# A change to a kernel

A Trainium2 kernel in raw Bass for eight cores. Each change is traced through the code before it is run; then its result is given, and at the end why.

## The inputs

From the reference program:

~~~python
kernel_name = 'mk_recurrent_d2_jaxref_1024_e987e1'
~~~

The reference program's inputs, by name, type and shape, before any split over the cores:

~~~text
L0_attn_x: float32 [8, 2048, 1024]
L0_attn_W1: float32 [1024, 4096]
L0_attn_b1: float32 [4096]
L0_attn_W2: float32 [1024, 1024]
L0_attn_b2: float32 [1024]
L0_attn_gamma: float32 [1024]
L0_attn_beta: float32 [1024]
L0_ffn_routing_token: float32 [1024]
L0_ffn_gamma_l: float32 [1024]
L0_ffn_w1_l: float32 [512, 1024]
L0_ffn_b1_l: float32 [512]
L0_ffn_w2_l: float32 [1024, 512]
L0_ffn_b2_l: float32 [1024]
L0_ffn_gamma_h: float32 [1024]
L0_ffn_w1_h: float32 [4096, 1024]
L0_ffn_b1_h: float32 [4096]
L0_ffn_w2_h: float32 [1024, 4096]
L0_ffn_b2_h: float32 [1024]
L1_attn_Wq: float32 [1024, 1024]
L1_attn_bq: float32 [1024]
L1_attn_Wk: float32 [1024, 1024]
L1_attn_bk: float32 [1024]
L1_attn_Wv: float32 [1024, 1024]
L1_attn_bv: float32 [1024]
L1_ffn_w1_w: float32 [4096, 1024]
L1_ffn_w1_s: float32 [4096]
L1_ffn_w2_w: float32 [4096, 1024]
L1_ffn_w2_s: float32 [4096]
L1_ffn_h1_w: float32 [4096, 4096]
L1_ffn_h1_s: float32 [4096]
L1_ffn_h2_w: float32 [4096, 4096]
L1_ffn_h2_s: float32 [4096]
L1_ffn_w3_w: float32 [1024, 4096]
L1_ffn_w3_s: float32 [1024]
~~~

## The kernel

This version passes the check below. Parts that the changes do not touch are left out, as marked.

~~~python
import numpy as np
import ml_dtypes
from contextlib import ExitStack
import concourse.bass as bass
import concourse.mybir as mybir
from concourse.bass_utils import run_bass_kernel_spmd
F32 = mybir.dt.float32
BF16 = mybir.dt.bfloat16
I32 = mybir.dt.int32
AF = mybir.ActivationFunctionType
AX = mybir.AxisListType
OP = mybir.AluOpType
T = 2048
D = 1024
NCH = 8
NTT = 16
# ... lines 17 to 24 left out
def build_program():
    nc = bass.Bass("TRN2", target_bir_lowering=False)
    dtn = lambda n, s, d, k: nc.dram_tensor(n, s, d, kind=k).ap()
    xtok = dtn("xtok", [T, D], F32, "ExternalInput")
# ... lines 29 to 49 left out
    xrsp = internal("xrsp", [T, D], BF16)
# ... lines 51 to 56 left out
    sgsp = internal("sgsp", [D, T], BF16).rearrange("(c p) t -> p c t", p=128)
# ... lines 58 to 74 left out
    def big(name, kb, shape, dt):
        return at(name, 7.25 + kb, shape, dt)
    psP = es.enter_context(nc.psum_tensor("psP", [128, 8, 512], F32))
    def pb(b):
        return psP[:, b, :]
    def pbh(b):
        return psP[:, b, :].bitcast(BF16)
    _streams = {}
    def stream(name):
        if name not in _streams:
            _streams[name] = Ctr(nc, es, name)
        return _streams[name]
    ct = Ctr(nc, es, "ct")
    cs = Ctr(nc, es, "cs")
    cv = Ctr(nc, es, "cv")
    cg = Ctr(nc, es, "cg")
    Q = {"t": [], "s": [], "v": [], "g": [], "y": []}
    def dma(q, st, out, in_):
        st.n += 16
        Q[q].append(lambda e, o=out, i=in_, h=st.h: e.dma_start(out=o, in_=i).then_inc(h, 16))
        return (st, st.n)
    def y_dma(st, out, in_):
        return dma("y", st, out, in_)
# ... lines 98 to 102 left out
    def g_dma(st, out, in_):
        return dma("g", st, out, in_)
    def wt(q, ctr, v):
        if v > 0:
            Q[q].append(lambda e, h=ctr.h, vv=v: e.wait_ge(h, vv))
    def tok(ctr):
        return (ctr, ctr.n)
    def wk(q, *toks):
        for t in toks:
            if t is not None:
                wt(q, t[0], t[1])
    def TN(emit): Q["t"].append(emit)
    def SN(emit): Q["s"].append(emit)
    def VN(emit): Q["v"].append(emit)
    def _inc(q, ctr, emit):
        ctr.n += 1
        Q[q].append(lambda e, f=emit: f(e).then_inc(ctr.h, 1))
        return (ctr, ctr.n)
    def TI(emit): return _inc("t", ct, emit)
    def SI(emit): return _inc("s", cs, emit)
    def VI(emit): return _inc("v", cv, emit)
    def GI(emit): return _inc("g", cg, emit)
    VD = lambda: VN(lambda v: v.drain())
    bank_free = [None] * 8
    ring = list(range(8))
    def hold(b):
        wk("t", bank_free[b])
    def take():
# ... lines 131 to 139 stand in the diff
                  ("gl", 8), ("gh", 8), ("b1l", 4), ("b2l", 8), ("b1h", 32),
                  ("bq", 8), ("bk", 8), ("bv", 8), ("w1s", 32), ("w2s", 32),
                  ("h1s", 32), ("h2s", 32), ("w3s", 8)):
        VC[nm] = _o; _o += k
    VR = {}
    _o = 0
    for nm, k in (("b1", 4096), ("b2h", 1024), ("bv", 1024), ("b2", 1024), ("rt", 1024),
                  ("b2l", 1024), ("tb", 2048)):
        VR[nm] = _o; _o += k
    vrs = lambda nm, a, b: VROW[0:1, VR[nm] + a:VR[nm] + b]
    vcol = small("vcol", [128, 288], F32)
    vcs = lambda nm, j: vcol[:, VC[nm] + j:VC[nm] + j + 1]
# ... lines 152 to 154 left out
    eye_bf = small("eye_bf", [128, 128], BF16)
    hind_bf = small("hind_bf", [128, 128], BF16)
    sel2 = small("sel2", [128, 2, 128], F32)
    bns = [small(f"bns{i}", [128, 12], F32) for i in range(2)]
    mv = small("mv", [128, 16, 2], F32)
    ve = small("ve", [128, 16, 2], F32)
    sd = small("sd", [128, 16, 2], F32)
    c16 = {nm: small("c_" + nm, [128, 16], F32) for nm in
# ... lines 163 to 184 left out
    VI(lambda v: v.tensor_copy(eye_bf[:], eye[:]))
# ... lines 186 to 194 left out
    v2 = [big(f"v2{i}", 72 + 8 * i, [128, NTT, 256], BF16) for i in range(2)]
    pt = [big(f"pt{i}", 88 + 4 * i, [128, 2048], BF16) for i in range(3)]
    b1v_bf = big("b1v_bf", 124, [1, D], BF16)
    au = big("au", 126, [128, NCH, NTT, 130], BF16)
    gl = big("gl", 158.5, [128, 4, T], BF16)
    NX = 6
    xt0 = [big(f"xt0{i}", 100 + 4 * i, [128, D], F32) for i in range(NX)]
    rtb = big("rtb", 88, [128, D], F32)
    sjunk = big("sjunk", 92, [128, D], BF16)
    w1lf = [big(f"w1lf{i}", kb, [128, 4, 512], F32) for i, kb in enumerate((80, 60))]
# ... lines 205 to 218 stand in the diff
        if tt < NTT:
            sl = tt % NX
            if x0_free[sl] is not None:
                wk("y", *x0_free[sl])
            x0_ld[tt] = y_dma(qx0[sl], xt0[sl][:], xtok[tt * 128:(tt + 1) * 128, :])
    for tt in range(4):
        load_x0(tt)
    k_rt = y_dma(stream("qrt"), rtb[:], vrs("rt", 0, 1024).partition_broadcast(128))
    w1lv = w1lT.rearrange("(c p) n -> p c n", p=128)
    qw1l = [stream("qw1l0"), stream("qw1l1")]
    ld_w1l = [y_dma(qw1l[0], w1lf[0][:], w1lv[:, 0:4, :])]
    for tt in range(4, NX):
        load_x0(tt)
    ld_w1l.append(y_dma(qw1l[1], w1lf[1][:], w1lv[:, 4:8, :]))
    wk("g", x0_ld[3])
    ld_wu[0] = g_dma(qwu[0], wuqk[0][:], Wuqk[0, :, :, :])
    ld_wv[0] = g_dma(qwv, wv2[:], Wv2[0, :, :, :])
    ld_b1v = g_dma(stream("qb1v"), b1v_bf[:], vrs("b1", 1024, 2048))
    def fold_w1l(hf):
        wk("v", ld_w1l[hf])
        for c in range(4):
            (VN if c < 3 else VI)(lambda v, c=c, hf=hf: v.tensor_scalar(
                w1l[:, 4 * hf + c, :], w1lf[hf][:, c, :], vcs("gl", 4 * hf + c), None, OP.mult))
        return tok(cv)
    bank_of = {}
    def proj_uqk(p, nm, g, half):
# ... lines 245 to 260 left out
        SI(lambda s, dst=dst, g=g, b=b, bj=bj: s.activation(
            dst[:, g * 512:(g + 1) * 512], pb(b), AF.Silu, bias=vcs("b1", bj)))
        give(b, tok(cs))
        proj_done[(p, nm, g)] = tok(cs)
    def proj_v2(p, tp, t2):
# ... lines 266 to 269 left out
        tt = 2 * tp + t2
        for c in range(NCH):
            TN(lambda t, c=c, tt=tt, t2=t2, b=b: t.matmul(
                pb(b)[:, t2 * 256:(t2 + 1) * 256], xn[:, c, tt * 128:(tt + 1) * 128], wv2[:, c, :],
                start=(c == 0), stop=False))
        (TN if t2 == 0 else TI)(lambda t, t2=t2, b=b, p=p: t.matmul(
# ... lines 276 to 280 left out
        SI(lambda s, tp=tp, b=b, p=p: s.activation(
            v2[(p // 2) % 2][:, 2 * tp:2 * tp + 2, :], pb(b).rearrange("p (t n) -> p t n", t=2), AF.Silu))
        give(b, tok(cs))
        proj_done[(p, "v")] = proj_done[(p + 1, "v")] = tok(cs)
    proj_done = {}
# ... lines 286 to 292 stand in the diff
    k_xr = {}
    R, NM, RQ, RR, NR = (c16[n] for n in ("rstd", "nmr", "rq", "rr", "nmrr"))
    def stats(bl):
        B4 = slice(4 * bl, 4 * bl + 4)
        for tt in range(4 * bl, 4 * bl + 4):
            sl = tt % NX
            bs = bns[tt % 2]
            wk("v", x0_ld[tt])
            VD()
            VN(lambda v, sl=sl, bs=bs: v.bn_stats(bs[:, 0:6], xt0[sl][:, 0:512]))
            VN(lambda v, sl=sl, bs=bs: v.bn_stats(bs[:, 6:12], xt0[sl][:, 512:1024]))
            VD()
            VN(lambda v, tt=tt, bs=bs: v.bn_aggr(mv[:, tt, :], bs[:]))
        VD()
        VN(lambda v, B4=B4: v.tensor_scalar(ve[:, B4, 0], mv[:, B4, 1], 1e-5, None, OP.add))
        VI(lambda v, B4=B4: v.tensor_copy(ve[:, B4, 1], mv[:, B4, 1]))
        wk("s", tok(cv))
        SI(lambda s, B4=B4: s.activation(sd[:, B4, :], ve[:, B4, :], AF.Sqrt))
        wk("v", tok(cs))
        VN(lambda v, B4=B4: v.reciprocal(R[:, B4], sd[:, B4, 0]))
        VD()
        VN(lambda v, B4=B4: v.scalar_tensor_tensor(NM[:, B4], mv[:, B4, 0], -1.0, R[:, B4], OP.mult, OP.mult))
        VN(lambda v, B4=B4: v.tensor_tensor(RQ[:, B4], sd[:, B4, 1], R[:, B4], OP.mult))
        VD()
        VN(lambda v, B4=B4: v.tensor_scalar(RQ[:, B4], RQ[:, B4], 1e-12 / 32.0, None, OP.max))
        VD()
        VN(lambda v, B4=B4: v.reciprocal(RQ[:, B4], RQ[:, B4]))
        VD()
        VN(lambda v, B4=B4: v.tensor_tensor(RR[:, B4], R[:, B4], RQ[:, B4], OP.mult))
        k_st[bl] = VI(lambda v, B4=B4: v.tensor_tensor(NR[:, B4], NM[:, B4], RQ[:, B4], OP.mult))
# ... lines 323 to 328 stand in the diff
            k_n = SI(lambda s, tt=tt, sl=sl, s2=s2: s.activation(
                xnb[s2][:], xt0[sl][:], AF.Identity, bias=c16["nmr"][:, tt:tt + 1],
                scale=c16["rstd"][:, tt:tt + 1]))
        else:
            wk("g", xnb_free[s2])
# ... lines 334 to 350 stand in the diff
            (TN if c < NCH - 1 else TI)(lambda t, c=c, b=b, s2=s2: t.transpose(
                pbh(b)[:, c * 128:(c + 1) * 128], xnb[s2][:, c * 128:(c + 1) * 128], eye_bf[:]))
        xnb_free[s2] = tok(ct)
        wk("v", tok(ct))
        VI(lambda v, tt=tt, b=b: v.tensor_copy(
            xn[:, :, tt * 128:(tt + 1) * 128], pbh(b).rearrange("p (c n) -> p c n", c=NCH)))
        give(b, tok(cv))
        k_xn[tt // 4] = tok(cv)
# ... lines 359 to 367 stand in the diff
        give(b, tok(cs))
        k_xr[tt // 4] = tok(cs)
        wk("v", k_rt)
        VD()
        k_s = VI(lambda v, tt=tt, sl=sl: v.scalar_tensor_tensor(
            sjunk[:], xt0[sl][:], mv[:, tt, 0:1], rtb[:], OP.subtract, OP.mult,
            accum_out=c16["sraw"][:, tt:tt + 1]))
        x0_free[sl] = (k_n, k_r, k_s)
        load_x0(tt + NX)
    def light1(bl, m):
        b = take()
        for c in range(NCH):
            (TN if c < NCH - 1 else TI)(lambda t, c=c, b=b, m=m: t.matmul(
# ... lines 381 to 383 left out
        SI(lambda s, m=m, b=b, bl=bl: s.activation(
            gl[:, m, bl * 512:(bl + 1) * 512], pb(b), AF.Gelu, bias=vcs("b1l", m)))
        give(b, tok(cs))
    stats(0)
    rows = {}
    for tt in range(2):
        rows[tt] = scale_rows(tt)
    for tt in range(4):
# ... lines 392 to 427 left out
    k_phaseA = (tok(ct), tok(cs), tok(cv), tok(cg))
# ... lines 429 to 433 left out
        TI(lambda t, b=b: t.transpose(pb(b)[0:16, 0:128], col, eye[:]))
        wk("v", tok(ct))
        VI(lambda v, b=b: v.tensor_copy(srt[:], pb(b)[0:16, 0:128]))
# ... lines 437 to 439 left out
    def routing():
# ... lines 441 to 474 left out
        for tt in range(NTT):
# ... lines 476 to 490 left out
        row_ops = [
# ... lines 492 to 494 left out
            lambda v: v.tensor_scalar(cell(3), cell(2), -1.0, float(NHEAVY), OP.mult, OP.add),
            lambda v: v.tensor_scalar(erow[:], srow[:], cell(2), None, OP.is_equal),
            lambda v: v.tensor_tensor_scan(jrow[:], erow[:], erow[:], 0.0, OP.add, OP.max),
            lambda v: v.tensor_scalar(jrow[:], jrow[:], cell(3), None, OP.is_le),
            lambda v: v.tensor_tensor(erow[:], erow[:], jrow[:], OP.mult),
            lambda v: v.tensor_scalar(jrow[:], srow[:], cell(2), None, OP.is_lt),
            lambda v: v.tensor_tensor(erow[:], erow[:], jrow[:], OP.add),
            lambda v: v.tensor_tensor_scan(jrow[:], erow[:], erow[:], 0.0, OP.add, OP.max),
            lambda v: v.tensor_tensor(row4[:], row4[:], jrow[:], OP.subtract),
            lambda v: v.scalar_tensor_tensor(jrow[:], jrow[:], -1.0, row4[:], OP.add, OP.subtract),
            lambda v: v.tensor_tensor(jrow[:], jrow[:], erow[:], OP.mult),
            lambda v: v.tensor_tensor(jrow[:], jrow[:], row4[:], OP.add)]
        for i, f in enumerate(row_ops):
            yield (0.3 if i == 3 else 4.5 if i in (5, 10) else 2.5), 0
            VD()
            VN(f)
        yield 2.5, 0
        VD()
        k = VI(lambda v: v.tensor_copy(srow[:].bitcast(I32), jrow[:]))
        wk("y", k)
        k = y_dma(stream("qr8"), dest_d, srow[:].bitcast(I32))
        wk("y", k)
# ... lines 517 to 523 stand in the diff
        qtab = stream("qtab")
        for tt in range(NTT):
            qtab.n += 16
            Q["g"].append(lambda g, tt=tt: g.indirect_dma_start(
                tab_d, bass.IndirectOffsetOnAxis(desti[:, tt:tt + 1], 0), tokid[:, tt:tt + 1], None
                ).then_inc(qtab.h, 16))
# ... lines 530 to 541 stand in the diff
            Q["g"].append(lambda g, st=st: g.indirect_dma_start(
# ... lines 543 to 549 stand in the diff
        yield 0, 16
        for c in range(NCH):
            for hf in range(2):
# ... lines 553 to 558 stand in the diff
    def cast_dram(nm, a, b):
        g_dma(qcast[nm], bdst[nm][a:b, :, :], bsrc[nm][a:b, :, :])
    cast_list = []
    for nm in ("w1", "w2"):
        cast_list += [(nm, i, i + 4) for i in range(0, 32, 4)]
    cast_list += [("h1", i, i + 1) for i in range(32)]
    def cast_next():
        if cast_list:
            wk("g", tok(ct))
            cast_dram(*cast_list.pop(0))
# ... lines 569 to 572 left out
    W2c = big("W2c", 174.5, [128, NCH, D], BF16)
    w2l = big("w2l", 190.5, [128, 4, D], BF16)
# ... lines 575 to 583 left out
        sl = j % 2
        wk("y", k, w2s_free[sl])
        w2_ld[j] = y_dma(qw2[sl], w2s[sl][:], W2d[(j % 8) * 128:(j % 8 + 1) * 128, :])
    def w2_sum(j):
        sl = j % 2
        wk("v", w2_ld[j])
        VD()
        if j == 0:
            VN(lambda v, sl=sl: v.tensor_scalar(accW[:], w2s[sl][:], vcs("gm", 0), None, OP.mult))
            VI(lambda v, sl=sl: v.tensor_scalar(accB[:], w2s[sl][:], vcs("bt", 0), None, OP.mult))
        else:
            VN(lambda v, sl=sl, j=j: v.scalar_tensor_tensor(
                accW[:], w2s[sl][:], vcs("gm", j), accW[:], OP.mult, OP.add))
            VI(lambda v, sl=sl, j=j: v.scalar_tensor_tensor(
                accB[:], w2s[sl][:], vcs("bt", j), accB[:], OP.mult, OP.add))
        w2s_free[sl] = tok(cv)
        w2_load(None)
# ... lines 601 to 603 left out
        TI(lambda t, b=b, f=f: t.matmul(pb(b), ones_f[:], accW[:, f * 512:(f + 1) * 512], start=True, stop=True))
        wk("v", tok(ct))
        VI(lambda v, b=b, f=f: v.tensor_scalar(accW[:, f * 512:(f + 1) * 512], pb(b), 1.0 / D, None, OP.mult))
        give(b, tok(cv))
    k_accW = [None]
# ... lines 609 to 611 left out
        sl = j % 2
# ... lines 613 to 615 left out
        VI(lambda v, sl=sl, c=c: v.scalar_tensor_tensor(
            W2c[:, c, :], w2s[sl][:], vcs("gm", c), accW[:], OP.mult, OP.subtract))
# ... lines 618 to 628 left out
        VI(lambda v, c=c, b=b, hf=hf: v.tensor_scalar(
            xrhT[:, c, hf * 512:(hf + 1) * 512], pbh(b)[:, 0:512], vcs("gh", c), None, OP.mult))
# ... lines 631 to 639 left out
        sl = n % 8
        wk("g", w1h_free[sl])
        w1h_ld[n] = g_dma(qw1h[sl], w1hs[sl][:], w1ht[n, :, :])
    def fills(p):
        out = []
        if p < 7:
# ... lines 646 to 654 left out
            if n % 2 == 0:
# ... lines 656 to 658 left out
                if n + 2 < 8:
                    out.append((0, lambda: load_wv(n + 2)))
            for g in range(NTG):
                for h in range(2):
                    out.append((1, lambda g=g, h=h: proj_uqk(n, "u", g, h)))
        else:
            def begin():
                wk("g", tok(ct), tok(cs), tok(cv))
                for n in range(4):
                    load_w1h(n)
            out.append((1, lambda: None))
            out.append((1, begin))
        return out
    wu_free = {}
    def load_wu(p):
        wk("g", tok(ct))
        ld_wu[p] = g_dma(qwu[p % 2], wuqk[p % 2][:], Wuqk[p, :, :, :])
    def load_wv(p):
        wk("g", tok(ct))
        ld_wv[p // 2] = g_dma(qwv, wv2[:], Wv2[p // 2, :, :, :])
    for b in range(8):
        wk("t", bank_free[b])
    ring[:] = [7]
    bank_free[7] = None
    SETS = (0, 4)
    set_free = [None, None]
    pt_free = [None] * 3
    wk("s", *k_phaseA)
    av_free = [None]
    pend = []
    un = [0]
    def av_unit(u):
        ents, sl, ex = u
        wk("t", ex)
        for i, (p, g, tk) in enumerate(ents):
            if tk == 0:
                wk("t", av_free[0])
            for h in range(2):
                (TI if h == 1 else TN)(lambda t, p=p, tk=tk, sl=sl, i=i, h=h: t.matmul(
# ... lines 698 to 700 left out
                    start=(tk == 0), stop=(tk == NTT - 1), tile_position=(0, 64 * h), skip_group_check=True))
            if tk == NTT - 1:
                wk("v", tok(ct), proj_done[(p, "u", g)])
                VI(lambda v, p=p, g=g: v.scalar_tensor_tensor(
                    au[:, p, 4 * g:4 * g + 4, 0:128], psP[:, 6, :].rearrange("p (t n) -> p t n", t=4), 1.0 / 2048.0,
                    u_p[p % 2][:, g * 512:(g + 1) * 512].rearrange("p (t n) -> p t n", t=4), OP.mult, OP.mult))
# ... lines 707 to 710 left out
        sl = un[0] % 3
# ... lines 712 to 726 left out
        SI(lambda s, sl=sl, n=n, base=base: s.activation(
            pt[sl][:, 0:n * 1024], psP[:, base:base + 2 * n, :], AF.Silu))
# ... lines 729 to 745 left out
    for ui, (which, ents) in enumerate(units):
# ... lines 747 to 756 left out
        while k < len(fl) and done <= tot * (step - 1) / 40.0:
# ... lines 758 to 762 left out
        for d in range(7):
            if 0 <= ui + d - 1 < len(closes) and closes[ui + d - 1]:
                room = UNIT * (d + 1)
                break
        while job is not None:
# ... lines 768 to 772 left out
            elif len(job) > 2 and (not ring or backlog + job[0] > 1.6):
                break
            elif backlog + job[0] > room + 0.6:
                break
            else:
                backlog += job[0]
# ... lines 779 to 791 stand in the diff
    w2hs = [big(f"w2hs{i}", kb, [128, 8, 512], BF16) for i, kb in enumerate((64, 80, 72))]
    c2b = big("c2b", 88, [128, D], F32)
    gjunk = big("gjunk", 92, [128, 128], F32)
# ... lines 795 to 800 stand in the diff
    w2h_ld = {}
    k_B = (tok(ct), tok(cs), tok(cv))
    for q in ("t", "s", "v", "y", "g"):
# ... lines 804 to 806 left out
    k1 = y_dma(stream("qb2h"), b2hl[:], vrs("b2h", 0, 1024).partition_broadcast(128))
    k2 = y_dma(stream("qb2l"), hidt[:], vrs("b2l", 0, 1024).partition_broadcast(128))
    k3 = y_dma(stream("qb2"), c2b[:], vrs("b2", 0, 1024).partition_broadcast(128))
    k_hl = y_dma(stream("qhl"), hrow[NHEAVY:NHEAVY + 1, :], vrs("b2l", 0, 1024))
    def load_w2h(n):
        if n >= 8:
            return
        f, j = n // 4, n % 4
        sl = n % 3
        wk("g", w2h_free[sl])
        w2h_ld[n] = g_dma(qw2h[sl], w2hs[sl][:],
                          w2hr[8 * j:8 * j + 8, :, f * 512:(f + 1) * 512].rearrange("k p n -> p k n"))
    ring[:] = list(range(8))
    for b in range(8):
        bank_free[b] = None
# ... lines 822 to 829 left out
        VN(lambda v, tt=tt, b=b: v.scalar_tensor_tensor(
            gjunk[:], pb(b)[:, 0:128], 1.0 / D, eye[:], OP.mult, OP.mult,
            accum_out=c16["ssq"][:, tt:tt + 1]))
        VI(lambda v, tt=tt, b=b: v.tensor_scalar(
            c16["mu"][:, tt:tt + 1], pb(b)[:, 128:129], 1.0 / D, None, OP.mult))
# ... lines 835 to 837 left out
    for ht in range(32):
        sl = ht % 8
        wk("t", w1h_ld[ht])
        for hf in range(2):
# ... lines 842 to 847 left out
            if ht == 30 and hf == 0:
                wk("s", k_b2)
            gh_ready[ht] = SI(lambda s, ht=ht, b=b, hf=hf: s.activation(
                gh[:, ht, hf * 512:(hf + 1) * 512], pb(b), AF.Gelu, bias=vcs("b1h", ht)))
            give(b, tok(cs))
        w1h_free[sl] = tok(ct)
        load_w1h(ht + 8)
        if ht % 2 == 1:
            gram(ht // 2)
        if ht in (2, 4):
            f = ht // 2 - 1
            b = take()
            TI(lambda t, b=b, f=f: t.matmul(pb(b), ones_f[:], accB[:, f * 512:(f + 1) * 512],
                                            start=True, stop=True))
            wk("v", tok(ct), k3)
            VI(lambda v, b=b, f=f: v.tensor_tensor(
                c2b[:, f * 512:(f + 1) * 512], c2b[:, f * 512:(f + 1) * 512], pb(b), OP.add))
            give(b, tok(cv))
        if ht == 6:
            wk("v", k1, k2)
            k_b2 = VI(lambda v: v.tensor_tensor(b2hl[:], b2hl[:], hidt[:], OP.add))
# ... lines 869 to 876 stand in the diff
    VD()
    VN(lambda v: v.tensor_tensor(c16["ra1"][:], c16["mu"][:], c16["mu"][:], OP.mult))
    VD()
    VN(lambda v: v.tensor_tensor(c16["ssq"][:], c16["ssq"][:], c16["ra1"][:], OP.subtract))
    VD()
    k = VI(lambda v: v.tensor_scalar(c16["ssq"][:], c16["ssq"][:], 1e-5, None, OP.add))
    wk("s", k)
    k = SI(lambda s: s.activation(c16["ra1"][:], c16["ssq"][:], AF.Sqrt))
    wk("v", k)
    k_rsa = VI(lambda v: v.reciprocal(c16["rsa"][:], c16["ra1"][:]))
    for q in ("v", "y"):
        wk(q, tok(ct))
    st_h = [None] * 8
    for f in range(2):
        for j in range(4):
# ... lines 892 to 896 left out
            for st in range(8):
                if j == 0:
                    hold(st)
                for kk in range(8):
                    ht = 8 * j + kk
                    (TI if kk == 7 else TN)(lambda t, st=st, ht=ht, kk=kk, sl=sl: t.matmul(
                        pb(st), gh[:, ht, st * 128:(st + 1) * 128], w2hs[sl][:, kk, :],
                        start=(ht == 0), stop=(ht == 31)))
                if j == 3:
                    wk("v", tok(ct), st_h[st])
                    VD()
                    VI(lambda v, st=st, f=f: v.tensor_tensor(
                        hst[st][:], pb(st), b2hl[:, f * 512:(f + 1) * 512], OP.add))
                    bank_free[st] = tok(cv)
                    wk("y", tok(cv))
# ... lines 912 to 1041 stand in the diff
    xn = xn1
    hA = big("hA", 32, [128, 32, QT2], BF16)
    hB = big("hB", 64, [128, 32, QT2], BF16)
    wsl = [big(f"wsl{i}", 96 + 8 * i, [128, 32, 128], BF16) for i in range(NW)]
# ... lines 1046 to 1055 left out
    v_p2 = [sba(f"v_p2{i}", [128, NTT, 128], BF16) for i in range(3)]
# ... lines 1057 to 1102 left out
        VN(lambda v, w=w, p=p: v.tensor_reduce(
            scq[w][:, p:p + 1], raw[:], axis=AX.X, op=OP.max, apply_absolute_value=True))
        VD()
        VN(lambda v, w=w, p=p: v.tensor_scalar(scq[w][:, p:p + 1], scq[w][:, p:p + 1],
                                               1.0 / 127.0, 1e-8, OP.mult, OP.max))
        VD()
        VN(lambda v, w=w, p=p: v.reciprocal(nrm[:, 15:16], scq[w][:, p:p + 1]))
# ... lines 1110 to 1119 left out
        pb = pbh(b)
# ... lines 1121 to 1127 left out
        VI(lambda v, w=w, o=o, pb=pb: v.tensor_copy(
            wT[w][:, :, o:o + 128], pb.rearrange("p (c n) -> p c n", c=NCH)))
# ... lines 1130 to 1142 left out
        VI(lambda v, w=w, dst=dst, g=g, p=p, b=b, bnm=bnm: v.tensor_scalar(
            dst[:, g * 512:(g + 1) * 512], pb(b), scq[w][:, p:p + 1], vcs(bnm, p),
            OP.mult, OP.add))
# ... lines 1146 to 1169 left out
        sl = j % 2
# ... lines 1171 to 1173 left out
        VI(lambda v, src=src, sl=sl, Gs=Gs: v.tensor_tensor(qsq[sl][:], src[:, Gs], src[:, Gs], OP.mult))
        nsq[j] = tok(cv)
    def norm_mm(p, j):
        sl = j % 2
        b = take()
        wk("t", nsq[j])
        TI(lambda t, sl=sl, b=b: t.matmul(pb(b), hind_bf[:], qsq[sl][:], start=True, stop=True))
        qsq_free[sl] = tok(ct)
        wk("v", tok(ct))
        VI(lambda v, j=j, b=b: v.reduce_max(nrm[:, j:j + 1], pb(b), axis=AX.X))
# ... lines 1184 to 1205 left out
        VI(lambda v, p=p, b=b: v.tensor_scalar(nbias[p % 2][:], pb(b)[:, 0:2], -0.125, None, OP.mult))
# ... lines 1207 to 1214 left out
            def f():
                rdy[(w, pp)] = quant_turn(w, pp)
# ... lines 1217 to 1277 left out
        VI(lambda v, b=b: v.reciprocal(rcb[:], pb(b)))
        give(b, tok(cv))
        VD()
        sl = fin_n[0] % 2
        fin_n[0] += 1
        wk("v", st_ctx[sl])
        VI(lambda v, p=p, sl=sl: v.scalar_tensor_tensor(
            cst2[sl][:], cxf[:], scq["v"][:, p:p + 1], rcb[:], OP.mult, OP.mult))
# ... lines 1286 to 1288 left out
    def attn(p, g, grp):
        n = grp_n[0]
        grp_n[0] += 1
        sl = n % 3
# ... lines 1293 to 1315 left out
        for h in range(2):
            emitter = SN if h == 0 else SI
            emitter(lambda s, p=p, sl=sl, h=h: s.activation(
                pt2[sl][:, h * 1024:(h + 1) * 1024], psP[:, 2 * h:2 * h + 2, :], AF.Exp,
                bias=nbias[p % 2][:, h:h + 1], scale=0.125))
# ... lines 1321 to 1392 left out
        sl = j % CB
# ... lines 1394 to 1401 left out
    def combo(gsrc=None, gtok=None):
# ... lines 1403 to 1405 left out
        sl = j % CB
# ... lines 1407 to 1412 left out
        VN(lambda v, oc=oc, sl=sl, g=g: v.scalar_tensor_tensor(
            cmb["r"][sl][:], cmb["c"][sl][:], vcs("bv", oc), g, OP.add, OP.mult))
        VD()
        VN(lambda v, sl=sl: v.tensor_tensor(cmb["x"][sl][:], cmb["x"][sl][:], cmb["s"][sl][:], OP.add))
        VD()
        VI(lambda v, sl=sl: v.tensor_tensor(cmb["r"][sl][:], cmb["r"][sl][:], cmb["x"][sl][:], OP.add))
        cmb["free"][sl] = tok(cv)
        wk("y", tok(cv))
        y_dma(cmb["st"][sl], yv[:, oc, Qs], cmb["r"][sl][:])
# ... lines 1422 to 1427 left out
    def wide_queue(Qi, nm, j):
        return "y" if Qi == 0 and nm == "h1" and j < NW else "g"
    def load_wide(i, Qi, nm, j):
        q = wide_queue(Qi, nm, j)
        if nm in kept and Qi == 0:
            g_dma(wstreams["g"][i][0], wsl[i][:], bsrc[nm][j, :, :])
            wk("y", tok(wstreams["g"][i][0]))
            ld = tok(wstreams["g"][i][0])
            return ld, y_dma(qkeep[i], bdst[nm][j, :, :], wsl[i][:].rearrange("p k n -> p (k n)"))
        if j == 0:
            for st in (qkeep if nm in kept else [qcast[nm]]):
# ... lines 1439 to 1445 stand in the diff
        t1_free = [None, None]
        for Qi in range(NQ2):
            Qs = slice(Qi * QT2, (Qi + 1) * QT2)
            for tt in range(4 * Qi, 4 * Qi + 4):
                wk("t", xn1_ready.get(tt))
            for h2 in range(16):
# ... lines 1452 to 1454 left out
                for hh in range(2):
                    ht = 2 * h2 + hh
                    dma(q, wstreams[q][i][hh], wsl[i][:, hh * 16:hh * 16 + 8, :], bdst["w1"][ht, :, :])
                    dma(q, wstreams[q][i][hh], wsl[i][:, hh * 16 + 8:hh * 16 + 16, :], bdst["w2"][ht, :, :])
                    ld.append(tok(wstreams[q][i][hh]))
                for hh in range(2):
                    ht = 2 * h2 + hh
                    wk("t", ld[hh])
                    bks = []
                    for m in range(2):
                        b = take()
                        bks.append(b)
                        for c in range(NCH):
                            emitter = TN if c < NCH - 1 else TI
# ... lines 1469 to 1513 left out
            for oc in range(NCH):
# ... lines 1515 to 1518 left out
                for it in range(32):
                    if oc == 0:
                        wk("t", hA_r[it])
                    emitter = TN if it < 31 else TI
# ... lines 1523 to 1525 left out
                    if it % 4 == 3 and it < 31:
                        yield 4, "o", oc
# ... lines 1528 to 1534 left out
                SI(lambda s, oc=oc, sl=sl, b=b: s.activation(
                    gst[sl][:], pb(b), AF.Silu, scale=vcs("w3s", oc)))
                give(b, tok(cs))
                if Qi < NQ2 - 1:
                    wk("y", tok(cs))
                    y_dma(qg[sl], gsp[:, oc, Qs], gst[sl][:])
                    st_g[sl] = tok(qg[sl])
                else:
                    combo(gst[sl][:], tok(cs))
# ... lines 1544 to 1558 stand in the diff
    FIRST_TOTAL = sum(x[0] for x in first)
    SECOND_TOTAL = sum(x[0] for x in second)
    FIRST_SPAN = 490.0
    SECOND_SPAN = 380.0
    SIDE_TOTAL = sum(sum(x[0] for x in prep(p)) for p in range(1, 8)) + 258 * 6
    SIDE_SPAN = 7936.0 - SECOND_SPAN
    sg = side()
# ... lines 1566 to 1572 stand in the diff
        if stage == "in":
            while f_i < len(first) and f_done + first[f_i][0] / 2 <= FIRST_TOTAL * mdone / FIRST_SPAN:
                first[f_i][1]()
                f_done += first[f_i][0]
# ... lines 1577 to 1582 stand in the diff
            s_i += 1
        closing = (stage == "h" and tile == 31) or (stage == "o" and tile == 7)
        while (nxt is not None and not closing and s_i == len(second)
               and sdone + nxt[0] / 2 <= SIDE_TOTAL * (hdone - SECOND_SPAN) / SIDE_SPAN):
            if sdone == 0:
                for b in range(5):
                    hold(b)
            nxt[1]()
            sdone += nxt[0]
            nxt = next(sg, None)
        if nxt is None and not finished:
            combo_alloc()
            for _ in range(CB - 1):
# ... lines 1596 to 1599 left out
            combo()
    assert cmb["i"] == 32
    for i in range(CB):
        wk("y", tok(cmb["st"][i]))
# ... lines 1604 to 1610 stand in the diff
        wk("y", tok(st))
    blk = es.enter_context(nc.Block())
    def runner(key):
# ... lines 1614 to 1653 left out
    for nm, k in (("L0_attn_b1", 32), ("L0_attn_b2", 8), ("L0_attn_gamma", 8), ("L0_attn_beta", 8),
                  ("L0_ffn_routing_token", 8), ("L0_ffn_gamma_l", 8), ("L0_ffn_gamma_h", 8),
                  ("L0_ffn_b1_l", 4), ("L0_ffn_b2_l", 8), ("L0_ffn_b1_h", 32),
                  ("L1_attn_bq", 8), ("L1_attn_bk", 8), ("L1_attn_bv", 8), ("L1_ffn_w1_s", 32),
                  ("L1_ffn_w2_s", 32), ("L1_ffn_h1_s", 32), ("L1_ffn_h2_s", 32), ("L1_ffn_w3_s", 8)):
# ... lines 1659 to 1687 left out
~~~

## The check

Each version is built for the chip and then run in the instruction-level simulator with its race detector on. The run must end, and the outputs must be finite and agree with the reference within bounds. A version can fail by a data race, a semaphore race, a deadlock, NaN or inf, wrong values, a read of memory that it has not written, or a refusal by the build. The simulator fills memory that was never written with NaN and refuses most reads of bytes that still belong to an earlier tile.

## Change 1, to the kernel above

~~~diff
--- before.py
+++ after.py
@@ -131,9 +131,11 @@
         b = ring.pop(0)
         hold(b)
         return b
+    retired = set()
     def give(b, t):
         bank_free[b] = t
-        ring.append(b)
+        if b not in retired:
+            ring.append(b)
     VC = {}
     _o = 0
     for nm, k in (("b1", 32), ("b2", 8), ("gm", 8), ("bt", 8), ("rt", 8),
@@ -205,14 +207,14 @@
     xrT = big("xrT", 174.5, [128, NCH, 512], BF16)
     w1l = big("w1l", 182.5, [128, NCH, 512], BF16)
     xnb = [big(f"xnb{i}", 190.5 + 2 * i, [128, D], BF16) for i in range(2)]
-    xrb = [big(f"xrb{i}", 194.5 + 2 * i, [128, D], BF16) for i in range(2)]
+    xrb = [big(f"xrb{i}", kb, [128, D], BF16) for i, kb in enumerate((194.5, 196.5, 94, 96))]
     qwu = [stream("qwu0"), stream("qwu1")]
     qwv = stream("qwv")
     ld_wu = {}
     ld_wv = {}
     GI(lambda g: g.iota(tokid[:], [[128, 16]], base=0, channel_multiplier=1))
     qx0 = [stream(f"qx0{i}") for i in range(NX)]
-    qxr = [stream("qxr0"), stream("qxr1")]
+    qxr = [stream(f"qxr{i}") for i in range(4)]
     x0_free = [None] * NX
     x0_ld = {}
     def load_x0(tt):
@@ -286,7 +288,7 @@
     au_done = {}
     VN(lambda v: v.memset(au[:, :, :, 128:130], 1.0))
     xnb_free = [None, None]
-    xrb_free = [None, None]
+    xrb_free = [None] * 4
     xrT_free = [None]
     k_st = {}
     k_xn = {}
@@ -323,6 +325,7 @@
     def scale_rows(tt):
         sl = tt % NX
         s2 = tt % 2
+        s4 = tt % 4
         wk("g", k_st[tt // 4], x0_ld[tt])
         if tt < 4:
             wk("s", k_st[0], x0_ld[tt], xnb_free[s2])
@@ -334,17 +337,18 @@
             k_n = GI(lambda g, tt=tt, sl=sl, s2=s2: g.tensor_scalar(
                 xnb[s2][:], xt0[sl][:], c16["rstd"][:, tt:tt + 1], c16["nmr"][:, tt:tt + 1],
                 OP.mult, OP.add))
-        if xrb_free[s2] is not None:
-            wk("g", *xrb_free[s2])
-        k_r = GI(lambda g, tt=tt, sl=sl, s2=s2: g.tensor_scalar(
-            xrb[s2][:], xt0[sl][:], c16["rr"][:, tt:tt + 1], c16["nmrr"][:, tt:tt + 1],
+        if xrb_free[s4] is not None:
+            wk("g", *xrb_free[s4])
+        k_r = GI(lambda g, tt=tt, sl=sl, s4=s4: g.tensor_scalar(
+            xrb[s4][:], xt0[sl][:], c16["rr"][:, tt:tt + 1], c16["nmrr"][:, tt:tt + 1],
             OP.mult, OP.add))
         wk("y", k_r)
-        st = y_dma(qxr[s2], xrsp[tt * 128:(tt + 1) * 128, :], xrb[s2][:])
+        st = y_dma(qxr[s4], xrsp[tt * 128:(tt + 1) * 128, :], xrb[s4][:])
         return k_n, k_r, st
     def turn_rows(tt, k_n, k_r, st):
         sl = tt % NX
         s2 = tt % 2
+        s4 = tt % 4
         b = take()
         wk("t", k_n)
         for c in range(NCH):
@@ -359,9 +363,9 @@
         b = take()
         wk("t", k_r)
         for c in range(NCH):
-            (TN if c < NCH - 1 else TI)(lambda t, c=c, b=b, s2=s2: t.transpose(
-                pbh(b)[:, c * 128:(c + 1) * 128], xrb[s2][:, c * 128:(c + 1) * 128], eye_bf[:]))
-        xrb_free[s2] = (tok(ct), st)
+            (TN if c < NCH - 1 else TI)(lambda t, c=c, b=b, s4=s4: t.transpose(
+                pbh(b)[:, c * 128:(c + 1) * 128], xrb[s4][:, c * 128:(c + 1) * 128], eye_bf[:]))
+        xrb_free[s4] = (tok(ct), st)
         wk("s", tok(ct), xrT_free[0])
         SI(lambda s, tt=tt, b=b: s.copy(
             xrT[:, :, (tt % 4) * 128:(tt % 4 + 1) * 128], pbh(b).rearrange("p (c n) -> p c n", c=NCH)))
@@ -517,7 +521,11 @@
         k = y_words(stream("qr9"), desti[:], dest_d.rearrange("o (t p) -> p (o t)", p=128))
         w2_load(tok(cv))
         w2_load(None)
-        yield 0, 18
+        for j in range(8):
+            yield 0, 3
+            yield 2.8, 0
+            w2_sum(j)
+        k_accW[0] = tok(cv)
         wk("v", k)
         VI(lambda v: v.tensor_scalar(hdi[:], desti[:], NHEAVY, None, OP.min))
         wk("g", k)
@@ -530,12 +538,9 @@
         k_rows = tok(cv)
         wk("y", tok(qtab))
         k = y_words(stream("qr10"), sidx[:], tab_d[0:NHEAVY, :].rearrange("(t p) o -> p (t o)", p=128))
-        for j in range(8):
-            yield 2.8, 0
-            w2_sum(j)
-        k_accW[0] = tok(cv)
+        yield 0, 16
         wk("g", k, k_rows)
-        wk("g", (qxr[0], qxr[0].n), (qxr[1], qxr[1].n))
+        wk("g", *[tok(st) for st in qxr])
         qxg = stream("qxg")
         for st in range(8):
             qxg.n += 16
@@ -543,7 +548,6 @@
                 xrg[st][:], None, xrsp, bass.IndirectOffsetOnAxis(sidx[:, st:st + 1], 0)
                 ).then_inc(qxg.h, 16))
         k_gather[0] = tok(qxg)
-        yield 0, 8
         for f in range(2):
             yield 0.7, 0, 1
             w2_mean(f)
@@ -553,6 +557,7 @@
                 yield 0.8, 0, 1
                 heavy_turn(c, hf)
         for j in range(8, 16):
+            yield 0, 3
             yield 1.5, 0
             w2_centre(j)
     qcast = {nm: stream("qcast_" + nm) for nm in bsrc}
@@ -779,13 +784,15 @@
             job = next(rg, None)
             if job is None:
                 print("side jobs end at unit", ui, "of", len(units))
-        if ui % 8 == 4 and len(cast_list) > 8:
+        if ui % 7 == 4:
             cast_next()
     while job is not None:
         job = next(rg, None)
     while k < len(fl):
         fl[k][1]()
         k += 1
+    while cast_list:
+        cast_next()
     while pend:
         av_unit(pend.pop(0))
     gh = big("gh", 0, [128, 32, NHEAVY], BF16)
@@ -795,6 +802,17 @@
     b2hl = big("b2hl", 96, [128, D], F32)
     hidt = big("hidt", 60, [128, D], F32)
     hst = [big(f"hst{i}", 100 + 2 * i, [128, 512], F32) for i in range(8)]
+    tail_hg = [big(f"hg{i}", kb, [128, D], F32) for i, kb in enumerate((64, 68, 40, 44))]
+    tail_xt = [big(f"xt{i}", kb, [128, D], F32) for i, kb in enumerate((72, 76, 32, 36))]
+    qxt = [stream(f"qxt{i}") for i in range(4)]
+    xt_ld = {}
+    xt_free = [None] * 4
+    def xt_load(tt):
+        if tt >= NTT:
+            return
+        sl = tt if tt < 4 else tt % 2
+        wk("g", xt_free[sl])
+        xt_ld[tt] = g_dma(qxt[sl], tail_xt[sl][:], xtok[tt * 128:(tt + 1) * 128, :])
     qw2h = [stream(f"qw2h{i}") for i in range(3)]
     qhst = [stream(f"qhst{i}") for i in range(8)]
     w2h_free = [None] * 3
@@ -869,8 +887,8 @@
         if ht == 8:
             wk("g", tok(ct), tok(cv))
             g_dma(stream("qw2l"), w2l[:], w2lT.rearrange("(c p) n -> p c n", p=128))
-        if ht in (14, 20):
-            load_w2h((14, 20).index(ht))
+        if ht in (10, 15):
+            load_w2h((10, 15).index(ht))
         if ht == 28:
             w2h_free[2] = tok(ct)
             load_w2h(2)
@@ -912,130 +930,189 @@
                     st_h[st] = y_dma(qhst[st], hrow[st * 128:(st + 1) * 128, f * 512:(f + 1) * 512], hst[st][:])
             w2h_free[sl] = tok(ct)
             load_w2h(n + 3)
-            if j == 1:
-                for _ in range(4):
-                    cast_next()
+            if f == 1 and j == 1:
+                wk("g", tok(ct))
+                for tt in range(2):
+                    xt_load(tt)
+    hg, xt = tail_hg, tail_xt
+    sv = [big(f"sv{i}", kb, [128, D], F32) for i, kb in enumerate((80, 52))]
+    lg = [big(f"lg{i}", kb, [128, D], F32) for i, kb in enumerate((84, 48))]
+    sgb = [big(f"sgb{i}", kb, [128, D], BF16) for i, kb in enumerate((92, 56))]
+    xn1b = [big(f"xn1b{i}", kb, [128, D], BF16) for i, kb in enumerate((94, 58))]
+    sgt = [big(f"sgt{i}", kb, [128, NCH, 128], BF16) for i, kb in enumerate((124, 60))]
     xn1 = big("xn1", 0, [128, NCH, T], BF16)
-    hg = [big(f"hg{i}", 64 + 4 * i, [128, D], F32) for i in range(2)]
-    xt = [big(f"xt{i}", 72 + 4 * i, [128, D], F32) for i in range(2)]
-    sv = big("sv", 80, [128, D], F32)
-    lg = big("lg", 84, [128, D], F32)
-    sgb = big("sgb", 92, [128, D], BF16)
-    xn1b = big("xn1b", 94, [128, D], BF16)
-    sgt = big("sgt", 124, [128, NCH, 128], BF16)
-    qhg = [stream("qhg0"), stream("qhg1")]
-    qxt = [stream("qxt0"), stream("qxt1")]
-    qsg = stream("qsg")
+    qhg = [stream(f"qhg{i}") for i in range(4)]
+    qsg = [stream(f"qsg{i}") for i in range(2)]
     k_C = (tok(ct), tok(cs), tok(cv))
-    wk("y", *k_C)
     wk("g", *k_C)
     wk("g", k_hl, *st_h)
     hg_ld = {}
-    xt_ld = {}
-    hg_free = [None, None]
-    xt_free = [None, None]
-    st_sg = [None]
-    turned = [None]
+    hg_free = [None] * 4
+    st_sg = [None, None]
     xn1_ready = {}
-    def tail_load(tt):
+    tl = {}
+    two = lambda tt: tt % 2 if tt < 4 else 0
+    four = lambda tt: tt if tt < 4 else tt % 2
+    def hg_load(tt):
         if tt >= NTT:
             return
-        sl = tt % 2
+        sl = four(tt)
         wk("g", hg_free[sl])
         qhg[sl].n += 16
         Q["g"].append(lambda g, tt=tt, sl=sl: g.indirect_dma_start(
             hg[sl][:], None, hrow, bass.IndirectOffsetOnAxis(hdi[:, tt:tt + 1], 0)).then_inc(qhg[sl].h, 16))
         hg_ld[tt] = tok(qhg[sl])
-        wk("g", xt_free[sl])
-        xt_ld[tt] = g_dma(qxt[sl], xt[sl][:], xtok[tt * 128:(tt + 1) * 128, :])
-    def tail_turn(tt, k_x, k_sg):
+    def t_light(tt, bks):
+        tl[tt] = {"b": bks}
+        for f in range(2):
+            hold(bks[2 + f])
+            for c in range(4):
+                (TN if c < 3 else TI)(lambda t, c=c, f=f, tt=tt, b=bks[2 + f]: t.matmul(
+                    pb(b), gl[:, c, tt * 128:(tt + 1) * 128], w2l[:, c, f * 512:(f + 1) * 512],
+                    start=(c == 0), stop=(c == 3)))
+        tl[tt]["l"] = tok(ct)
+    def t_proj(tt):
+        for f in range(2):
+            b = tl[tt]["b"][f]
+            hold(b)
+            for c in range(NCH):
+                (TN if c < NCH - 1 else TI)(lambda t, c=c, f=f, tt=tt, b=b: t.matmul(
+                    pb(b), au[:, c, tt, 0:128], W2c[:, c, f * 512:(f + 1) * 512],
+                    start=(c == 0), stop=(c == NCH - 1)))
+        tl[tt]["w"] = tok(ct)
+    def t_gate(tt):
+        i, sl, bks = two(tt), four(tt), tl[tt]["b"]
+        wk("v", tl[tt]["l"], hg_ld[tt])
+        VD()
+        for f in range(2):
+            (VN if f == 0 else VI)(lambda v, f=f, sl=sl, i=i, b=bks[2 + f]: v.tensor_tensor(
+                lg[i][:, f * 512:(f + 1) * 512], pb(b), hg[sl][:, f * 512:(f + 1) * 512], OP.add))
+        bank_free[bks[2]] = bank_free[bks[3]] = hg_free[sl] = tok(cv)
+        wk("s", tok(cv))
+        tl[tt]["g"] = SI(lambda s, i=i: s.activation(lg[i][:], lg[i][:], AF.Silu))
+        if tt >= 2:
+            hg_load(tt + 2)
+    def t_scale(tt):
+        i, bks = two(tt), tl[tt]["b"]
+        wk("v", tl[tt]["w"])
+        VD()
+        for f in range(2):
+            (VN if f == 0 else VI)(lambda v, f=f, tt=tt, i=i, b=bks[f]: v.scalar_tensor_tensor(
+                sv[i][:, f * 512:(f + 1) * 512], pb(b), c16["rsa"][:, tt:tt + 1],
+                c2b[:, f * 512:(f + 1) * 512], OP.mult, OP.add))
+        bank_free[bks[0]] = bank_free[bks[1]] = tok(cv)
+    def t_join(tt):
+        i = two(tt)
+        wk("v", tl[tt]["g"], sg_turned.get(i))
+        VD()
+        tl[tt]["sg"] = VI(lambda v, i=i: v.tensor_tensor(sgb[i][:], sv[i][:], lg[i][:], OP.mult))
+    def t_stats(tt):
+        i, sl = two(tt), four(tt)
+        wk("v", xt_ld[tt])
+        VD()
+        VN(lambda v, sl=sl, i=i: v.tensor_tensor(xt[sl][:], xt[sl][:], sgb[i][:], OP.add))
+        VD()
+        bs = bns[tt % 2]
+        VN(lambda v, sl=sl, bs=bs: v.bn_stats(bs[:, 0:6], xt[sl][:, 0:512]))
+        VN(lambda v, sl=sl, bs=bs: v.bn_stats(bs[:, 6:12], xt[sl][:, 512:1024]))
+        VD()
+        VN(lambda v, tt=tt, bs=bs: v.bn_aggr(mv[:, tt, :], bs[:]))
+        VD()
+        tl[tt]["sd"] = VI(lambda v, tt=tt: v.tensor_scalar(
+            c16["sd1"][:, tt:tt + 1], mv[:, tt, 1:2], 1e-5, None, OP.add))
+    def t_root(tt, n):
+        wk("s", tl[tt]["sd"])
+        k = SI(lambda s, a=tt - n + 1, e=tt + 1: s.activation(c16["ra1"][:, a:e], c16["sd1"][:, a:e], AF.Sqrt))
+        for t in range(tt - n + 1, tt + 1):
+            tl[t]["ro"] = k
+    def t_bias(tt, n):
+        wk("v", tl[tt]["ro"])
+        VN(lambda v, a=tt - n + 1, e=tt + 1: v.reciprocal(c16["rr"][:, a:e], c16["ra1"][:, a:e]))
+        VD()
+        k = VI(lambda v, a=tt - n + 1, e=tt + 1: v.scalar_tensor_tensor(
+            c16["nm1"][:, a:e], mv[:, a:e, 0], -1.0, c16["rr"][:, a:e], OP.mult, OP.mult))
+        for t in range(tt - n + 1, tt + 1):
+            tl[t]["nm"] = k
+    def t_norm(tt):
+        i, sl = two(tt), four(tt)
+        wk("s", tl[tt]["nm"], x_turned.get(i))
+        tl[tt]["x"] = xt_free[sl] = SI(lambda s, tt=tt, sl=sl, i=i: s.activation(
+            xn1b[i][:], xt[sl][:], AF.Identity, bias=c16["nm1"][:, tt:tt + 1], scale=c16["rr"][:, tt:tt + 1]))
+        if tt >= 2:
+            xt_load(tt + 2)
+    x_turned = {}
+    sg_turned = {}
+    def t_turn_x(tt):
+        i = two(tt)
         b = take()
-        wk("t", k_x)
+        wk("t", tl[tt]["x"])
         for c in range(NCH):
-            (TN if c < NCH - 1 else TI)(lambda t, c=c, b=b: t.transpose(
-                pbh(b)[:, c * 128:(c + 1) * 128], xn1b[:, c * 128:(c + 1) * 128], eye_bf[:]))
+            (TN if c < NCH - 1 else TI)(lambda t, c=c, b=b, i=i: t.transpose(
+                pbh(b)[:, c * 128:(c + 1) * 128], xn1b[i][:, c * 128:(c + 1) * 128], eye_bf[:]))
+        x_turned[i] = tok(ct)
         wk("v", tok(ct))
         VI(lambda v, tt=tt, b=b: v.tensor_copy(
             xn1[:, :, tt * 128:(tt + 1) * 128], pbh(b).rearrange("p (c n) -> p c n", c=NCH)))
         give(b, tok(cv))
         xn1_ready[tt] = tok(cv)
+    def t_turn_sg(tt):
+        i = two(tt)
         b = take()
-        wk("t", k_sg)
+        wk("t", tl[tt]["sg"])
         for c in range(NCH):
-            (TN if c < NCH - 1 else TI)(lambda t, c=c, b=b: t.transpose(
-                pbh(b)[:, c * 128:(c + 1) * 128], sgb[:, c * 128:(c + 1) * 128], eye_bf[:]))
-        turned[0] = tok(ct)
-        wk("s", tok(ct), st_sg[0])
-        SI(lambda s, b=b: s.copy(sgt[:], pbh(b).rearrange("p (c n) -> p c n", c=NCH)))
+            (TN if c < NCH - 1 else TI)(lambda t, c=c, b=b, i=i: t.transpose(
+                pbh(b)[:, c * 128:(c + 1) * 128], sgb[i][:, c * 128:(c + 1) * 128], eye_bf[:]))
+        sg_turned[i] = tok(ct)
+        wk("s", tok(ct), st_sg[i])
+        SI(lambda s, b=b, i=i: s.copy(sgt[i][:], pbh(b).rearrange("p (c n) -> p c n", c=NCH)))
         give(b, tok(cs))
         wk("g", tok(cs))
-        st_sg[0] = g_dma(qsg, sgsp[:, :, tt * 128:(tt + 1) * 128], sgt[:])
-    due = []
-    def tail(tt):
-        sl = tt % 2
-        for b in range(4):
-            hold(b)
-        for f in range(2):
-            for c in range(4):
-                (TN if c < 3 else TI)(lambda t, c=c, f=f, tt=tt: t.matmul(
-                    pb(2 + f), gl[:, c, tt * 128:(tt + 1) * 128], w2l[:, c, f * 512:(f + 1) * 512],
-                    start=(c == 0), stop=(c == 3)))
-        k_l = tok(ct)
-        for f in range(2):
-            for c in range(NCH):
-                (TN if c < NCH - 1 else TI)(lambda t, c=c, f=f, tt=tt: t.matmul(
-                    pb(f), au[:, c, tt, 0:128], W2c[:, c, f * 512:(f + 1) * 512],
-                    start=(c == 0), stop=(c == NCH - 1)))
-        k_w = tok(ct)
-        if due:
-            tail_turn(*due.pop())
-        wk("v", k_l, hg_ld[tt])
-        VD()
-        for f in range(2):
-            (VN if f == 0 else VI)(lambda v, f=f, sl=sl: v.tensor_tensor(
-                lg[:, f * 512:(f + 1) * 512], pb(2 + f), hg[sl][:, f * 512:(f + 1) * 512], OP.add))
-        bank_free[2] = bank_free[3] = hg_free[sl] = tok(cv)
-        wk("s", tok(cv))
-        k_g = SI(lambda s: s.activation(lg[:], lg[:], AF.Silu))
-        wk("v", k_w)
-        for f in range(2):
-            (VN if f == 0 else VI)(lambda v, f=f, tt=tt: v.scalar_tensor_tensor(
-                sv[:, f * 512:(f + 1) * 512], pb(f), c16["rsa"][:, tt:tt + 1],
-                c2b[:, f * 512:(f + 1) * 512], OP.mult, OP.add))
-        bank_free[0] = bank_free[1] = tok(cv)
-        wk("v", k_g, turned[0])
-        VD()
-        k_sg = VI(lambda v: v.tensor_tensor(sgb[:], sv[:], lg[:], OP.mult))
-        wk("v", xt_ld[tt])
-        VD()
-        VN(lambda v, sl=sl: v.tensor_tensor(xt[sl][:], xt[sl][:], sgb[:], OP.add))
-        VD()
-        bs = bns[0]
-        VN(lambda v, sl=sl: v.bn_stats(bs[:, 0:6], xt[sl][:, 0:512]))
-        VN(lambda v, sl=sl: v.bn_stats(bs[:, 6:12], xt[sl][:, 512:1024]))
-        VD()
-        VN(lambda v, tt=tt: v.bn_aggr(mv[:, tt, :], bs[:]))
-        VD()
-        k = VI(lambda v, tt=tt: v.tensor_scalar(c16["sd1"][:, tt:tt + 1], mv[:, tt, 1:2], 1e-5, None, OP.add))
-        wk("s", k)
-        k = SI(lambda s, tt=tt: s.activation(c16["ra1"][:, tt:tt + 1], c16["sd1"][:, tt:tt + 1], AF.Sqrt))
-        wk("v", k)
-        VN(lambda v, tt=tt: v.reciprocal(c16["rr"][:, tt:tt + 1], c16["ra1"][:, tt:tt + 1]))
-        VD()
-        k = VI(lambda v, tt=tt: v.scalar_tensor_tensor(
-            c16["nm1"][:, tt:tt + 1], mv[:, tt, 0:1], -1.0, c16["rr"][:, tt:tt + 1], OP.mult, OP.mult))
-        wk("s", k, turned[0])
-        k_x = SI(lambda s, tt=tt, sl=sl: s.activation(
-            xn1b[:], xt[sl][:], AF.Identity, bias=c16["nm1"][:, tt:tt + 1], scale=c16["rr"][:, tt:tt + 1]))
-        xt_free[sl] = k_x
-        tail_load(tt + 2)
-        due.append((tt, k_x, k_sg))
-    ring[:] = [5, 6, 7]
-    tail_load(0)
-    tail_load(1)
+        st_sg[i] = g_dma(qsg[i], sgsp[:, :, tt * 128:(tt + 1) * 128], sgt[i][:])
+    for tt in (0, 1):
+        hg_load(tt)
+    for tt in (2, 3):
+        hg_load(tt)
+    for tt in (2, 3):
+        xt_load(tt)
     wk("t", k_rsa, tok(stream("qw2l")), k_W2c[0])
-    for tt in range(5):
-        tail(tt)
+    QUAD = ((0, 1, 2, 3), (4, 5, 6, 7))
+    ring[:] = []
+    def turn_with(f, tt, b):
+        ring.append(b)
+        f(tt)
+        ring.remove(b)
+    for tt in (0, 1):
+        t_light(tt, QUAD[tt])
+        t_proj(tt)
+    for tt in (0, 1):
+        t_gate(tt)
+        t_scale(tt)
+    for tt in (2, 3):
+        t_light(tt, QUAD[tt - 2])
+        t_proj(tt)
+    for tt in (0, 1):
+        t_join(tt)
+        t_stats(tt)
+    t_root(1, 2)
+    for tt in (2, 3):
+        t_gate(tt)
+        t_scale(tt)
+    t_bias(1, 2)
+    for tt in (0, 1):
+        t_norm(tt)
+        turn_with(t_turn_sg, tt, 2 + 4 * tt)
+    for tt in (2, 3):
+        t_join(tt)
+        t_stats(tt)
+    t_root(3, 2)
+    for tt in (0, 1):
+        turn_with(t_turn_x, tt, 3 + 4 * tt)
+    t_bias(3, 2)
+    for tt in (2, 3):
+        t_norm(tt)
+        turn_with(t_turn_sg, tt, 0 + 4 * (tt - 2))
+    for tt in (2, 3):
+        turn_with(t_turn_x, tt, 1 + 4 * (tt - 2))
     QT2 = 512
     NQ2 = T // QT2
     NW = 3
@@ -1439,7 +1516,7 @@
                 wk("g", tok(st))
                 wk(q, tok(st))
         return dma(q, wstreams[q][i][0], wsl[i][:], bdst[nm][j, :, :]), None
-    wk("y", *k_C, *st_h, tok(qcast["w1"]), tok(qcast["w2"]))
+    wk("y", *k_C, *st_h, tok(qcast["w1"]), tok(qcast["w2"]), hg_ld[3])
     def main():
         hA_r = [None] * 32
         hB_r = [None] * 32
@@ -1544,15 +1621,29 @@
                     gcomb[sl] = tok(cv)
                 yield 4, "o", oc
     gcomb = [None, None]
-    first = []
-    for tt in range(5, NTT):
-        first.append((10, lambda tt=tt: tail(tt)))
-    first.append((3, lambda: tail_turn(*due.pop())))
+    first = [(1, lambda: wk("v", tok(ct), tok(cs), *st_sg))]
+    for tt in range(4, NTT + 1):
+        steps = []
+        if tt < NTT:
+            steps.append((8, lambda tt=tt: t_light(tt, (0, 1, 2, 3))))
+        if tt > 4:
+            steps.append((4, lambda tt=tt: t_turn_x(tt - 1)))
+        if tt < NTT:
+            steps.append((16, lambda tt=tt: t_proj(tt)))
+        if tt > 4:
+            steps.append((4, lambda tt=tt: t_turn_sg(tt - 1)))
+        if tt < NTT:
+            for f in (t_gate, t_scale, t_join, t_stats):
+                steps.append((4, lambda f=f, tt=tt: f(tt)))
+            steps.append((4, lambda tt=tt: t_root(tt, 1)))
+            steps.append((4, lambda tt=tt: t_bias(tt, 1)))
+            steps.append((4, lambda tt=tt: t_norm(tt)))
+        first += steps
     def open_attention():
         k = (tok(ct), tok(cs), tok(cv))
-        wk("y", *k, st_sg[0])
+        wk("y", *k, *st_sg)
         wk("v", *k)
-        wk("s", *k, *st_h, st_sg[0], *[xt_ld[t] for t in (14, 15)])
+        wk("s", *k, *st_h, *st_sg, *[xt_ld[t] for t in (14, 15)])
         wk("t", *[xn1_ready[t] for t in range(4, NTT)])
         issue_raw(0)
     second = [(0, open_attention)] + prep(0)
@@ -1566,7 +1657,7 @@
     nxt = next(sg)
     f_i = f_done = s_i = s_done = mdone = hdone = sdone = 0
     finished = False
-    ring[:] = [5, 6, 7]
+    ring[:] = [4, 5, 6, 7]
     wk("s", *st_h)
     for step, stage, tile in main():
         mdone += step
@@ -1577,6 +1668,9 @@
                 f_i += 1
             continue
         hdone += step
+        retired.add(4)
+        if 4 in ring:
+            ring.remove(4)
         while s_i < len(second) and s_done + second[s_i][0] / 2 <= SECOND_TOTAL * hdone / SECOND_SPAN:
             second[s_i][1]()
             s_done += second[s_i][0]
@@ -1604,7 +1698,7 @@
     for i in range(2):
         wk("y", st_g[i])
         wk("y", st_ctx[i])
-    wk("y", st_sg[0], *st_h, tok(ct), tok(cs), tok(cv), tok(cg))
+    wk("y", *st_sg, *st_h, tok(ct), tok(cs), tok(cv), tok(cg))
     for nm in qcast:
         wk("y", tok(qcast[nm]))
     for st in qkeep:
~~~

### Trace

1. Hunks in diff order.
 - `give` gains a `retired` set, which touches the PSUM ring.
 - `xrb` goes from 2 to 4 buffers, the new ones at kb 94 and 96. `qxr` gets 4 streams and `xrb_free` 4 entries. `scale_rows` and `turn_rows` index by `tt % 4`.
 - In routing, the eight `w2_sum` calls move ahead of the `hdi` computation. The gather waits on all `qxr` streams. Yields are re-timed.
 - Casts are paced by `ui % 7` and drained before `gh`. The casts inside the heavy loop go.
 - `tail_hg` and `tail_xt` get 4 slots each, with an early `xt_load`. `load_w2h` moves to ht 10 and 15.
 - The tail is split into stages, with second copies of `sv`, `lg`, `sgb`, `xn1b` and `sgt` at kb 48 to 62. Tiles 0..3 run on `QUAD` banks.
 - The y wait gains `hg_ld[3]`. `first` is rebuilt. The ring becomes `[4,5,6,7]`, and 4 is retired at stage "h". End waits use `*st_sg`.

2. Ring and `retired`. During "in" the ring holds 4..7 and the tail owns 0..3. At the first non-"in" step `retired.add(4)` runs, and 4 leaves the ring if present. If `main` holds it then, its `give` still sets `bank_free[4]` but does not append. Attention later runs `for b in range(5): hold(b)`, which reads that `bank_free[4]`. The ring then has 3 banks, the old count.

3. Tail banks. PE runs light/proj 0 on banks 0..3 and 1 on 4..7. `t_gate(0)` and `t_scale(0)` set `bank_free` for 0..3 before `t_light(2)` and `t_proj(2)` hold them. `turn_with(t_turn_sg, 0, 2)` comes after `t_gate(2)`, so `take` holds on gate 2's token. Bank 6 follows gate 3. `t_turn_x` for 0 and 1 uses 3 and 7, then sg for 2 and 3 uses 0 and 4 after `t_scale`, then x uses 1 and 5. `turn_with` appends, pops, re-appends through `give`, and removes, so the ring returns to `[]`. No bank is shared without a hold.

4. Could the tail deadlock? Every `wk` names a token of an instruction emitted earlier, and each queue is in emission order. `t_light(2)` waits for gate 0, which waits for light 0 and `hg_ld[0]`, which waits for `k_C`. There is no cycle.

5. Tail bytes. `gh` spans 0..64. `hg[2]`/`hg[3]` at 40..48 and `xt[2]`/`xt[3]` at 32..40 load after `wk("g", *k_C)`. `lg[1]` 48..52, `sv[1]` 52..56, `sgb[1]` 56..58, `xn1b[1]` 58..60 and `sgt[1]` 60..62 are disjoint, and are written after PE tokens later than the last `gh` matmul. `xn1` is 0..32.
 The early `xt_load(0)`, `xt_load(1)` write 72..80, which is `w2hs[2]`. n=5 is its last use (n=2, 5), and `wk("g", tok(ct))` follows n=5's matmuls. Ordered.

6. Slot reuse. `t_gate(2)` loads hg 4 into slot 0 after `hg_free[0]` from gate 0. `t_norm(2)` loads xt 4 into slot 0 after norm 0. For tt=10, slot 0: `xt_load(10)` is emitted in `t_norm(8)` and waits for norm 8. Last: `t_norm(15)` calls `xt_load(17)`, which returns.
 `sgb`: `t_join(5)` waits for `sg_turned[0]` from `t_turn_sg(4)`, emitted before it. `xn1b`: `t_norm(5)` waits for `x_turned[0]` from `t_turn_x(4)`. `sgt[0]` waits for `st_sg[0]`. The DVE chains have drains between dependent pairs.

7. Does `hA` (32..64) overwrite live data? PE's first main matmul follows `xn1_ready[0..3]`, hence norms 0..3 and all DVE reads of `xt[2]`, `xt[3]`, `hg[2]`, `hg[3]`. The store from `sgt[1]` is covered for the Vector queue by `first[0]`, `wk("v", tok(ct), tok(cs), *st_sg)`. The writer of `hA` is in left-out lines.

8. Routing. `w2_sum` now precedes `hdi`. Each `w2_sum` waits for `w2_ld[j]`, loaded on y behind `wk("y", k)` of `qr8`, so the row store is finished before DVE writes `accW`. `k_rows` now follows the sums. The address of `accW` is left out.

9. `load_w2h` at ht 10 and 15: `load_w1h(ht + 8)` just before makes Pool wait for PE through that ht. Which heavy-phase buffers share 64..72 and 80..88 is left out. The casts keep `qcast` counts consistent, since y waits on `tok(qcast[...])` after all are issued.

10. Now the `xrb` addresses. Each is `[128, 1024]` bf16, 2 KiB. `xrb[2]` is 94..96 and `xrb[3]` 96..98. In phase A the neighbours are `rtb` 88..92, `sjunk` 92..94 and `xt0` from 100, so there is no overlap. But `pt[i]` is at `88 + 4 * i`, 4 KiB each: `pt[1]` is 92..96 and `pt[2]` 96..100. Both new buffers lie under `pt`. Previously both `xrb` lay at 194.5..198.5, away from `pt`.

11. Who reads `xrb[2]` and `xrb[3]` last? For tt=14 and tt=15, PE transposes (ct) and the stores `st = y_dma(qxr[s4], xrsp[...], xrb[s4][:])`. With four stores per stream, completion is 64 on each. `xrb_free[2]` is waited on by Pool at tt=6, 10 and 14, so the last such wait covers tt=10's store (48). Nothing in the loop waits for 64 on `qxr2` or `qxr3`, since tt=18 does not exist.

12. Who overwrites them? ACT, with `pt[sl][:, 0:n * 1024]`, `xrb[3]` in unit 2 and `xrb[2]` in unit 4 (`sl = un[0] % 3`). Its printed guard is `wk("s", *k_phaseA)`, with `k_phaseA = (tok(ct), tok(cs), tok(cv), tok(cg))`. These are four compute counters. `k_r` in cg says only that `xrb` was written, not that the DMA has read it. `pt_free` starts as None for all three slots.

13. Is there a transitive path? The first printed wait on full `qxr` counts is `wk("g", *[tok(st) for st in qxr])` in routing. It is on Pool, behind the table scatter, `w2_sum` and `yield 0, 16`, and guards the gather and what Pool issues after it. Early attention units are emitted before those side jobs finish. Other y transfers do not help either: no printed wait puts ACT behind a later one before these units, and the Trainium skill's DMA page says that completion is not FIFO per issuing engine. Lines 392 to 427 and 712 to 726 are left out and could hold a wait, but none of the hunks adds one for the new addresses.

14. Weighing. Ring, tail banks, slots and drains close. The open item is the DMA read of `xrb[2]`/`xrb[3]` (tt=14, 15) against ACT's first writes over them through `pt[1]`/`pt[2]`, with no printed semaphore between them. In time the stores would probably finish first, so values would likely be right, but a detector that demands ordering should report it. The forecast is a data race, early in attention, with real doubt from the left-out lines.

Verdict before the run: it fails with a data race (chance of passing: 42 in 100).

### Result

The version failed with a data race.

~~~text
RaceCondition: Single-core race (core 0)
WRITE(pt2_94) without proper synchronization with prior op READ(xrb3_115) that updates qxr3 to 64, but this WRITE only waited on qxr3 >= 48. The prior op is SDMA packets on HWDGE queue of SP (qSPDynamicHW) engines 0,1,2,3,4,5,6,7,8,9,10,11,12,13,14,15 (#36 on engine 0).
Prior Instruction I-33942 :  SP DMACopy out=[dt.bfloat16@xrsp_set+1966080:[[1024, 128], [1, 1024]]] in=[dt.bfloat16@xrb3_115_set:[[1024, 128], [1, 1024]]] queue=qSPDynamicHW mode=Copy oob_is_err=True cce_op=AluOpType.bypass single_packet=False ant_dge_precooked=True  update:S[qxr3]+=16
Current Instruction I-25970 : ACT Activation out=[dt.bfloat16@pt2_94_set:[[2048, 128], [1, 2048]]] in=[dt.float32@psP_set:[[4096, 128], [1, 2048]], 0, 1, 0] func=ActivationFunctionType.Silu  update:S[cs]++1
~~~

## Trying a fix

Steps 10 to 14 found it: the SP store of `xrb[3]` for tt=15, `xrsp` offset 1966080, takes `qxr3` to 64, while ACT's `pt[2]` write is ordered only behind 48, tt=11's store. `xrb[2]` under `pt[1]` has the same gap, so the fix has ACT wait for both full counts.

~~~diff
--- before.py
+++ after.py
@@ -689,5 +689,5 @@
     set_free = [None, None]
     pt_free = [None] * 3
-    wk("s", *k_phaseA)
+    wk("s", *k_phaseA, tok(qxr[2]), tok(qxr[3]))
     av_free = [None]
     pend = []
~~~

All sixteen stores are emitted by then, so both tokens read 64 and each `pt` write on ACT follows the last reads of `xrb[2]` and `xrb[3]`. The stores wait only for phase A work, so no cycle arises, and no count or space total changes. The doubt is a later fault that the early stop hid: the moved `load_w2h` calls, the earlier `w2_sum`, or `hA` over the second tail buffers, whose neighbours are partly left out. Chance of passing: 76 in 100.

The patched version passed the check.

The run confirms the cure in the simulator; the patched version was not run on a chip. The patch supplies the missing order and keeps all four `xrb` buffers. It orders a little more than the bytes need: ACT waits for both streams before its first unit, though `pt[0]` at kb 88 to 92 touches neither buffer. The pass does not prove separately that `pt[1]` needed the `qxr[2]` token, nor does it prove the other hunks one by one.

## Why change 1 failed

The rule that decides comes from the Trainium skill's DMA page: only the full completion count shows that a transfer is done. `k_r` in `k_phaseA` proves that the buffer was written, not that the DMA has read it.

In the passing kernel both `xrb` buffers lay at 194.5 to 198.5, clear of `pt`. Of what later covers them, the `w2l` load is issued by Pool, after Pool's full `qxr` waits before the gather.

A chip has the same unordered pair, and a late store would put attention data into `xrsp`; harm depends on timing and was not run.

The trace in hindsight. The forecast was right, and steps 10 to 13 decided it. The message names one pair; `pt[1]` with `xrb[2]` is likely exposed too, and the patch covers both. The result settles the doubt over left-out lines 392 to 427 and 712 to 726: no wait there orders the last `qxr3` store before ACT's write. Steps 7, 8 and 9 left points open on unprinted lines (writer of `hA`, address of `accW`, neighbours in the heavy phase); the patched version keeps that code, and the check accepts it there.

To carry over. When a change moves or adds a DMA source buffer to bytes that a later phase reuses, check that something orders each later writer after the last store's read, such as its own wait for the full semaphore count or a wait on an engine that has waited for it; counters that only show the buffer was written, and in-loop reuse waits, do not by themselves cover each slot's final store.
